# A change to a kernel

A Trainium2 kernel in raw Bass. Each change is traced through the code before it is run; then its result is given, and at the end why.

## The inputs

From the reference program:

~~~python
kernel_name = 'mk_decoder_postln_d1_seqx_r8_3f331e'
~~~

The reference program's inputs, by name, type and shape:

~~~text
x: float32 [4, 512, 128]
ctx_768: float32 [4, 77, 96]
L0_attn_w_x: float32 [128, 128]
L0_attn_b_x: float32 [128]
L0_attn_w_y: float32 [128, 128]
L0_attn_b_y: float32 [128]
L0_attn_conv_w: float32 [4, 128]
L0_attn_conv_b: float32 [128]
L0_attn_gi_w: float32 [128, 128]
L0_attn_gi_b: float32 [128]
L0_attn_ga_w: float32 [128, 128]
L0_attn_ga_b: float32 [128]
L0_attn_a_param: float32 [128]
L0_xattn_Wq: float32 [128, 128]
L0_xattn_bq: float32 [128]
L0_xattn_Wk: float32 [96, 128]
L0_xattn_bk: float32 [128]
L0_xattn_Wv: float32 [96, 128]
L0_xattn_bv: float32 [128]
L0_xattn_Wo: float32 [128, 128]
L0_xattn_bo: float32 [128]
L0_ffn_fc1_A: float32 [32, 128, 64]
L0_ffn_fc1_B: float32 [32, 64, 512]
L0_ffn_fc2_A: float32 [32, 512, 64]
L0_ffn_fc2_B: float32 [32, 64, 128]
L0_ffn_fc1_logits: float32 [32]
L0_ffn_fc2_logits: float32 [32]
~~~

## The kernel

This version passes the check below. Parts that the changes do not touch are left out, as marked.

~~~python
from contextlib import ExitStack
import numpy as np
import concourse.bass as bass
from concourse import mybir
ALU = mybir.AluOpType
ACT = mybir.ActivationFunctionType
F32 = mybir.dt.float32
F32R = mybir.dt.float32r
AX_X = mybir.AxisListType.X
P = 128
B, T, D = 4, 512, 128
TPB = T // P
NT = B * TPB
M, DC = 77, 96
H = 16
HD = D // H
HH = H // 2
HALF = HH * M
NG = H // 4
QUAD = 4 * M
RT = -(-HALF // P)
PADW = RT * P
VC = HD + 1
NP_, R, F = 32, 64, 512
KT = NP_ * R // P
FT = F // P
TW = 4
C_GATE = 8.0
CLAMP = 10000.0
SCALE = float(HD) ** -0.5
EPS = 1e-5
V_CW, V_BX, V_BY, V_CB, V_GIB, V_GAB, V_AP, V_BQ, V_BO, V_N = 0, 4, 5, 6, 7, 8, 9, 10, 11, 12
W_X, W_Y, W_GI, W_GA, W_Q, W_O = range(6)
def build(nc, xT, vecs, wpack, kvpack, logits, a1T, b1, a2T, b2, ident, hmask, vmask, out):
    with ExitStack() as ctx:
        def sb(name, shape, dt=F32):
            return ctx.enter_context(nc.sbuf_tensor(name, shape, dt))
        def sem(name):
            return ctx.enter_context(nc.semaphore(name))
        xc = sb("xc", [P, B, T])
# ... lines 41 to 47 left out
        x2n = aa[:].rearrange("p b (t d) -> p (b t) d", d=D)
        x2T = yy
# ... lines 50 to 52 left out
        idn = sb("idn", [P, P])
# ... lines 54 to 60 left out
        a1 = sb("a1", [P, KT, D])
        b1s = sb("b1s", [P, KT, F])
        a2 = sb("a2", [P, KT, F])
        b2s = sb("b2s", [P, KT, D])
        w1 = sb("w1", [P, F])
        w2 = sb("w2", [P, FT, D])
        kh = sb("kh", [P, B * M], F32R)
        kl = sb("kl", [P, B * M], F32R)
        qh = sb("qh", [P, 2, T], F32R)
        ql = sb("ql", [P, 2, T], F32R)
        qs = sb("qs", [P, 2, NG, T], F32R)
        ks = sb("ks", [P, B, NG, QUAD], F32R)
        vhat = sb("vhat", [P, B, 2, RT, HH, VC])
        late = b1s[:, KT // 2:].rearrange("p k f -> p (k f)")
        zb = [late[:, 0:H * M], b2s[:].rearrange("p k d -> p (k d)")[:, 0:H * M]]
        pb = late[:, H * M:H * M + 2 * PADW].rearrange("p (f c) -> p f c", f=2)
        ptb = late[:, H * M + 2 * PADW:H * M + 4 * PADW].rearrange("p (f c) -> p f c", f=2)
        mx = sb("mx", [P, H])
        mc = sb("mc", [P, H])
        rden = sb("rden", [P, 2, H])
        st = sb("st", [P, 2, TPB, 6])
        mv = sb("mv", [P, 2, TPB, 2])
        ve = sb("ve", [P, 2, TPB])
        rs = sb("rs", [P, 2, TPB])
        nb = sb("nb", [P, 2, TPB])
        st3 = sb("st3", [P, TPB, 6])
        mv3 = sb("mv3", [P, TPB, 2])
        ve3 = sb("ve3", [P, TPB])
        rs3 = sb("rs3", [P, TPB])
# ... lines 90 to 92 left out
        ot = a1[:, 0:2 * TPB].rearrange("p (s t) d -> p s t d", t=TPB)
        rr = a1[:, 2 * TPB:3 * TPB]
        on = a1[:, 3 * TPB:3 * TPB + 2]
        onT = a1[:, 3 * TPB + 2:4 * TPB]
        hT = b1s[:, 0:2 * FT].rearrange("p (s f) t -> p s f t", f=FT)
        ps = ctx.enter_context(nc.psum_tensor("ps", [P, 8, 512], F32))
        bank = [ps[:, i, :] for i in range(8)]
        flat = ps[:].rearrange("p a c -> p (a c)")
        SC = flat[:, 0:H * M]
        PT = flat[:, 3 * 512:3 * 512 + PADW]
        OB, MB, FB = bank[5], bank[6], bank[7]
        ld = {n: sem(f"ld_{n}") for n in ("vec", "x0", "x1", "x2", "x3", "w", "w2", "kv", "lg", "a1",
                                          "b1a", "b1b", "b2", "a2a", "a2b", "id", "hm", "vm")}
        s_const = sem("const_ready")
        s_abs = sem("abs_a_param")
        s_sp_e = sem("softplus_exp")
        s_sp_l = sem("softplus_ln")
# ... lines 110 to 148 left out
        s_w2ps = sem("w2_in_psum")
        s_w2 = sem("w2_ready")
        s_sps = sem("scores_in_psum")
        s_z = sem("shifted_scores")
# ... lines 153 to 155 left out
        s_pt = sem("turned_probs_ready")
        s_o = sem("attention_in_psum")
        s_on = sem("attention_normed")
        s_ontps = sem("attention_turned")
        s_ont = sem("turned_attention_ready")
        s_rps = sem("r2_in_psum")
        s_var = sem("variance_ready")
        s_rstd = sem("rstd_ready")
        s_x2n = sem("ln2_ready")
        s_x2tps = sem("ln2_turned")
        s_x2t = sem("ln2_channel_major")
        s_hps = sem("hidden_in_psum")
        s_h = sem("hidden_ready")
        s_fps = sem("ffn_in_psum")
        s_r3 = sem("r3_ready")
        s_out = sem("output_ready")
        s_st = [sem(f"output_stored_{i}") for i in range(B)]
        s_var3 = sem("variance3_ready")
        s_rstd3 = sem("rstd3_ready")
        s_gin = sem("gated_input")
        s_pad = sem("probs_padding_zeroed")
        s_st2 = sem("ln2_statistics")
        s_dve = sem("vector_step")
        s_pool = sem("pool_step")
        block = ctx.enter_context(nc.Block())
        SLOTS = NT + 7
        def ffn_step(t):
            fb, u = divmod(t - 3, TPB)
            return (fb - 1, u) if 0 <= fb - 1 < B else None
        @block.sync
        def _(sp):
            sp.dma_start(w[:, 0:2], wpack[:, 0:2]).then_inc(ld["w"], 16)
            sp.dma_start(xc[:, 0], xT[:, 0]).then_inc(ld["x0"], 16)
            sp.dma_start(vec[:], vecs).then_inc(ld["vec"], 16)
            sp.dma_start(lg[:], logits.partition_broadcast(P)).then_inc(ld["lg"], 16)
            for b in range(1, B):
                sp.dma_start(xc[:, b], xT[:, b]).then_inc(ld[f"x{b}"], 16)
            sp.dma_start(w[:, 2:6], wpack[:, 2:6]).then_inc(ld["w2"], 16)
            sp.dma_start(kvp[:], kvpack).then_inc(ld["kv"], 16)
            sp.dma_start(vm[:], vmask).then_inc(ld["vm"], 16)
            sp.dma_start(hm[:], hmask).then_inc(ld["hm"], 16)
            sp.dma_start(a1[:], a1T).then_inc(ld["a1"], 16)
            sp.dma_start(idn[:], ident).then_inc(ld["id"], 16)
            sp.dma_start(b1s[:, 0:KT // 2], b1[:, 0:KT // 2]).then_inc(ld["b1a"], 16)
            sp.dma_start(b1s[:, KT // 2:], b1[:, KT // 2:]).then_inc(ld["b1b"], 16)
            sp.wait_ge(s_kh, 1)
            sp.wait_ge(s_kl, 1)
            sp.wait_ge(s_x2, B)
            for i, part in enumerate((kh, kl, kh, kl)):
                for g in range(NG):
                    sp.dma_start(ksr[32 * i:32 * i + 32, g], part[32 * g:32 * g + 32].bitcast(F32)).then_inc(s_kst, 16)
            sp.dma_start(b2s[:], b2).then_inc(ld["b2"], 16)
            sp.dma_start(a2[:, 0:KT // 2], a2T[:, 0:KT // 2]).then_inc(ld["a2a"], 16)
            sp.dma_start(a2[:, KT // 2:], a2T[:, KT // 2:]).then_inc(ld["a2b"], 16)
            for b in range(B):
                sp.wait_ge(s_qh, b + 1)
                sp.wait_ge(s_ql, b + 1)
                if b >= 2:
                    sp.wait_ge(s_sps, TPB * (b - 1))
                for i, part in enumerate((qh, qh, ql, ql)):
                    for g in range(NG):
                        sp.dma_start(qs[32 * i:32 * i + 32, b % 2, g].bitcast(F32),
                                     part[32 * g:32 * g + 32, b % 2].bitcast(F32)).then_inc(s_qs[b % 2], 16)
            for b in range(B):
                sp.wait_ge(s_out, b + 1)
                sp.dma_start(out[b].rearrange("(t p) d -> p t d", p=P), ot[:, b % 2]).then_inc(s_st[b], 16)
            for b in range(B):
                sp.wait_ge(s_st[b], 16)
        @block.tensor
        def _(pe):
# ... lines 226 to 240 left out
            mm(bank[4][:, 0:B * M].rearrange("p (b m) -> p b m", b=B), wk, ctxT[:, :, 0, :],
               start=True, stop=True).then_inc(s_kps, 1)
            pe.wait_ge(ld["w2"], 16)
            for b in range(B):
                for f in range(2):
# ... lines 246 to 248 left out
                    for i in range(RT):
                        at = (i * P) % M
                        last = mm(bank[5 + n % 2][:, i * HH * HD:(i + 1) * HH * HD], ctxr[:, b, at:at + P],
                                  wv[:, f * HH * HD:(f + 1) * HH * HD], start=True, stop=True)
                    last.then_inc(s_vps, 1)
                pe.wait_ge(s_x2, b + 1)
                if b == 0:
                    pe.wait_ge(s_x1, B)
                if b >= 2:
                    pe.wait_ge(s_gx, b - 1)
                mm(bank[b % 2], w[:, W_GI], x2[:, b], start=True, stop=True).then_inc(s_gxps, 1)
                if b == 0:
                    pe.wait_ge(s_y, B)
                if b >= 2:
                    pe.wait_ge(s_ga, b - 1)
                mm(bank[2 + b % 2], w[:, W_GA], x2[:, b], start=True, stop=True).then_inc(s_gaps, 1)
            pe.wait_ge(s_a1w, 1)
            for k in range(KT):
                if k % (KT // 2) == 0:
                    pe.wait_ge(ld["b1a" if k == 0 else "b1b"], 16)
                last = mm(FB, a1[:, k], b1s[:, k], start=(k == 0), stop=(k == KT - 1))
            last.then_inc(s_w1ps, 1)
            def w2_chunk(j):
                if j == 0:
                    pe.wait_ge(s_w1, 1)
                    pe.wait_ge(s_b2w, 1)
                    pe.wait_ge(ld["a2a"], 16)
                    pe.wait_ge(ld["a2b"], 16)
                else:
                    pe.wait_ge(s_w2, j)
                for k in range(KT):
                    last = mm(FB[:, 0:D], a2[:, k, j * P:(j + 1) * P], b2s[:, k], start=(k == 0), stop=(k == KT - 1))
                last.then_inc(s_w2ps, 1)
            def turn_r1(b):
                pe.wait_ge(s_r1, b + 1)
                if b == 0:
                    pe.wait_ge(ld["id"], 16)
                    pe.wait_ge(s_ga, B)
                    pe.wait_ge(s_kh, 1)
                    pe.wait_ge(s_kl, 1)
                if b >= 2:
                    pe.wait_ge(s_x1n, b - 1)
                for i in range(TPB):
                    last = nc.tensor.transpose(bank[3 + b % 2][:, i * P:(i + 1) * P],
                                               xc[:, b, i * P:(i + 1) * P], idn[:])
                last.then_inc(s_r1ps, 1)
            def turn_ln1(b):
                pe.wait_ge(s_x1n, b + 1)
                if b == 0:
                    pe.wait_ge(s_vhat, 2 * B)
                if b >= 1:
                    pe.wait_ge(s_x1b, b)
                for i in range(TPB):
                    last = nc.tensor.transpose(OB[:, i * P:(i + 1) * P], x1n[:, b * TPB + i], idn[:])
                last.then_inc(s_x1tps, 1)
            def project_q(b):
                pe.wait_ge(s_x1t, b + 1)
                if b >= 1:
                    pe.wait_ge(s_ql, b)
                mm(MB, w[:, W_Q], x2[:, b], start=True, stop=True).then_inc(s_qps, 1)
            turn_r1(0)
            w2_chunk(0)
            turn_ln1(0)
            turn_r1(1)
            project_q(0)
            w2_chunk(1)
            turn_ln1(1)
            turn_r1(2)
            project_q(1)
            w2_chunk(2)
            turn_ln1(2)
            turn_r1(3)
            project_q(2)
            w2_chunk(3)
            turn_ln1(3)
            project_q(3)
            def scores(t):
                b = t // TPB
                if t == 0:
                    pe.wait_ge(s_ks, 1)
                    pe.wait_ge(s_gx, B)
                if t % TPB == 0:
                    pe.wait_ge(s_qs[b % 2], 16 * 4 * NG * (b // 2 + 1))
                if t >= 1:
                    pe.wait_ge(s_z, t)
                for g in range(NG):
                    lo = g * QUAD
                    while lo < (g + 1) * QUAD:
                        hi = min((g + 1) * QUAD, (lo // 512 + 1) * 512)
                        last = mm(SC[:, lo:hi], qs[:, b % 2, g, (t % TPB) * P:(t % TPB + 1) * P],
                                  ks[:, b, g, lo - g * QUAD:hi - g * QUAD], start=True, stop=True)
                        lo = hi
                last.then_inc(s_sps, 1)
            def turn_probs(t, f):
                n = 2 * t + f
                pe.wait_ge(s_p, n + 1)
                if n == 0:
                    pe.wait_ge(s_x1n, B)
                    pe.wait_ge(s_pad, 1)
                else:
                    pe.wait_ge(s_pt, n)
                for i in range(RT):
                    last = nc.tensor.transpose(PT[:, i * P:(i + 1) * P], pb[:, f, i * P:(i + 1) * P], idn[:])
                last.then_inc(s_ptps, 1)
            def weigh_values(t, f):
                pe.wait_ge(s_pt, 2 * t + f + 1)
                if t == 0 and f == 0:
                    pe.wait_ge(s_x1b, B)
                if t >= 1 and f == 0:
                    pe.wait_ge(s_on, t)
                for i in range(RT):
                    last = mm(OB[:, f * HH * VC:(f + 1) * HH * VC], ptb[:, f, i * P:(i + 1) * P],
                              vhat[:, t // TPB, f, i].rearrange("p h c -> p (h c)"),
                              start=(i == 0), stop=(i == RT - 1))
                last.then_inc(s_o, 1)
            def turn_attention(t):
                pe.wait_ge(s_on, t + 1)
                if t == 0:
                    pe.wait_ge(s_ql, B)
                else:
                    pe.wait_ge(s_x2n, t)
                nc.tensor.transpose(MB[:, 0:P], on[:, t % 2], idn[:]).then_inc(s_ontps, 1)
            def project(t):
                c = slice((t % TPB) * P, (t % TPB + 1) * P)
                pe.wait_ge(s_ont, t + 1)
                mm(MB[:, P:2 * P], xc[:, t // TPB, c], idn[:], start=True, stop=False)
                mm(MB[:, P:2 * P], onT[:, t % 2], w[:, W_O], start=False, stop=True).then_inc(s_rps, 1)
            def ffn_turn(b):
                pe.wait_ge(s_x2n, TPB * (b + 1))
                if b == 0:
                    pe.wait_ge(s_w2, FT)
                else:
                    pe.wait_ge(s_r3, b)
                for i in range(TPB):
                    last = nc.tensor.transpose(FB[:, i * P:(i + 1) * P], x2n[:, b * TPB + i], idn[:])
                last.then_inc(s_x2tps, 1)
            def ffn_hidden(b, j):
                if j == 0:
                    pe.wait_ge(s_x2t, b + 1)
                else:
                    pe.wait_ge(s_h, FT * b + j)
                mm(FB, w1[:, j * P:(j + 1) * P], x2T[:, b % 2], start=True, stop=True).then_inc(s_hps, 1)
            def ffn_out(b, tiles):
                if 0 in tiles:
                    pe.wait_ge(s_h, FT * (b + 1))
                for i in tiles:
                    for j in range(FT):
                        last = mm(FB[:, i * P:(i + 1) * P], hT[:, b % 2, j, i * P:(i + 1) * P], w2[:, j],
                                  start=(j == 0), stop=(j == FT - 1))
                if TPB - 1 in tiles:
                    last.then_inc(s_fps, 1)
            scores(0)
            for t in range(SLOTS):
                fs = ffn_step(t)
                def fill(i):
                    if not fs:
                        return
                    b, u = fs
                    if u == 0 and i == 3:
                        ffn_turn(b)
                    elif u == 1:
                        ffn_hidden(b, i)
                    elif u == 2 and i in (0, 2):
                        ffn_out(b, [i // 2])
                    elif u == 3 and i in (0, 2):
                        ffn_out(b, [2 + i // 2])
                attend = 1 <= t <= NT
                after = 2 <= t < NT + 2
                if attend:
                    turn_probs(t - 1, 0)
                fill(0)
                if after:
                    turn_attention(t - 2)
                if attend:
                    turn_probs(t - 1, 1)
                    weigh_values(t - 1, 0)
                fill(1)
                if after:
                    project(t - 2)
                if attend:
                    weigh_values(t - 1, 1)
                fill(2)
                if t + 1 < NT:
                    scores(t + 1)
                fill(3)
        @block.scalar
        def _(act):
            def col(c):
                return vec[:, c:c + 1]
            fn = nc.scalar.activation
            act.wait_ge(s_abs, 1)
            fn(spt[:, 1:2], spt[:, 0:1], ACT.Exp, scale=-1.0).then_inc(s_sp_e, 1)
            act.wait_ge(s_lmax, 1)
            for i in range(2):
                last = fn(lg[:, i], lg[:, i], ACT.Exp, bias=lgm[:, i:i + 1], accum_out=lgs[:, i:i + 1])
            last.then_inc(s_lexp, 1)
            act.wait_ge(s_sp_e, 1)
            fn(spt[:, 2:3], spt[:, 1:2], ACT.Ln, bias=1.0).then_inc(s_sp_l, 1)
            act.wait_ge(s_const, 2)
            for b in range(B):
                act.wait_ge(s_x1ps, b + 1)
                fn(x1p[:, b, TW - 1:], bank[b % 2], ACT.Identity, bias=col(V_BX)).then_inc(s_x1, 1)
                act.wait_ge(s_yps, b + 1)
                fn(yy[:, b], bank[2 + b % 2], ACT.Gelu, bias=col(V_BY)).then_inc(s_y, 1)
                act.wait_ge(s_x1, b + 1)
                fn(x2[:, b], x1p[:, b, 0:T], ACT.Identity, scale=col(V_CW), bias=col(V_CB)).then_inc(s_tap0, 1)
            act.wait_ge(s_kps, 1)
            fn(kh[:], bank[4][:, 0:B * M], ACT.Identity, scale=SCALE).then_inc(s_kh, 1)
            for b in range(B):
                act.wait_ge(s_gxps, b + 1)
                fn(gx[:, b], bank[b % 2], ACT.Sigmoid, bias=col(V_GIB)).then_inc(s_gx, 1)
                act.wait_ge(s_gaps, b + 1)
                fn(aa[:, b], bank[2 + b % 2], ACT.Sigmoid, bias=col(V_GAB)).then_inc(s_ga, 1)
            act.wait_ge(s_nsp, 1)
            for b in range(B):
# ... lines 464 to 466 left out
            for b in range(B):
                act.wait_ge(s_u, b + 1)
                fn(uu[:, b], uu[:, b], ACT.Relu, scale=-1.0, bias=1.0).then_inc(s_um, 1)
                act.wait_ge(s_um, b + 1)
                fn(uu[:, b], uu[:, b], ACT.Sqrt).then_inc(s_mult, 1)
            act.wait_ge(s_w1ps, 1)
            nc.scalar.copy(w1[:], FB).then_inc(s_w1, 1)
            def take_w2(j):
                act.wait_ge(s_w2ps, j + 1)
                nc.scalar.copy(w2[:, j], FB[:, 0:D]).then_inc(s_w2, 1)
            def ln1(b):
                act.wait_ge(s_rstd, b + 1)
                if b == KSR0 // (TPB * D):
                    act.wait_ge(s_ks, 1)
                for i in range(TPB):
                    last = fn(x1n[:, b * TPB + i], bank[3 + b % 2][:, i * P:(i + 1) * P], ACT.Identity,
                              scale=rs[:, b % 2, i:i + 1], bias=nb[:, b % 2, i:i + 1])
                last.then_inc(s_x1n, 1)
            def take_ln1(b):
                act.wait_ge(s_x1tps, b + 1)
                nc.scalar.copy(x2[:, b], OB).then_inc(s_x1t, 1)
                fn(xc[:, b], OB, ACT.Identity, bias=col(V_BO)).then_inc(s_x1b, 1)
            def take_q(b):
                act.wait_ge(s_qps, b + 1)
                if b >= 2:
                    act.wait_ge(s_qs[b % 2], 16 * 4 * NG)
                fn(qh[:, b % 2], MB, ACT.Identity, bias=col(V_BQ)).then_inc(s_qh, 1)
            for b in range(B):
                ln1(b)
                take_w2(b)
                take_ln1(b)
                take_q(b)
            def probs(t, f):
                n = 2 * t + f
                act.wait_ge(s_zc, t + 1)
                if n >= 2:
                    act.wait_ge(s_ptps, n - 1)
                fn(pb[:, f, 0:HALF], zb[t % 2][:, f * HALF:(f + 1) * HALF], ACT.Exp).then_inc(s_p, 1)
            def take_probs(t, f):
                n = 2 * t + f
                act.wait_ge(s_ptps, n + 1)
                if n >= 2:
                    act.wait_ge(s_o, n - 1)
                nc.scalar.copy(ptb[:, f], PT).then_inc(s_pt, 1)
            def take_attention(t):
                act.wait_ge(s_ontps, t + 1)
                nc.scalar.copy(onT[:, t % 2], MB[:, 0:P]).then_inc(s_ont, 1)
            def ln2(t):
                act.wait_ge(s_rstd, B + t + 1)
                fn(x2n[:, t], MB[:, P:2 * P], ACT.Identity, scale=rs[:, t % 2, 0:1],
                   bias=nb[:, t % 2, 0:1]).then_inc(s_x2n, 1)
            def hidden(b, j):
                if b >= 2 and j == 0:
                    act.wait_ge(s_fps, b - 1)
                act.wait_ge(s_hps, FT * b + j + 1)
                fn(hT[:, b % 2, j], FB, ACT.Gelu_apprx_tanh).then_inc(s_h, 1)
            for t in range(SLOTS):
                attend = 1 <= t <= NT
                fs = ffn_step(t)
                hid = fs and fs[1] == 1
                if 3 <= t < NT + 3:
                    ln2(t - 3)
                if attend:
                    probs(t - 1, 0)
                    probs(t - 1, 1)
                if hid:
                    hidden(fs[0], 0)
                if attend:
                    take_probs(t - 1, 0)
                if hid:
                    hidden(fs[0], 1)
                if 2 <= t < NT + 2:
                    take_attention(t - 2)
                if attend:
                    take_probs(t - 1, 1)
                if hid:
                    hidden(fs[0], 2)
                    hidden(fs[0], 3)
                if fs and fs[1] == 0:
                    b = fs[0]
                    act.wait_ge(s_x2tps, b + 1)
                    nc.scalar.copy(x2T[:, b % 2], FB).then_inc(s_x2t, 1)
        @block.vector
        def _(dve):
            steps = [0]
            def step(ins):
                steps[0] += 1
                ins.then_inc(s_dve, 1)
                dve.wait_ge(s_dve, steps[0])
# ... lines 556 to 561 left out
            step(v.tensor_reduce(lgm[:], lg[:], AX_X, ALU.max))
            v.tensor_scalar(lgm[:], lgm[:], -1.0, None, ALU.mult).then_inc(s_lmax, 1)
            dve.wait_ge(s_lexp, 1)
            step(v.reciprocal(lgs[:], lgs[:]))
            hp = P // 2
            for i in range(2):
                for q in range(2):
                    last = v.tensor_scalar(wsel[q * hp:(q + 1) * hp, i],
                                           lg[q * hp:(q + 1) * hp, i].rearrange("p (k q) -> p q k", q=2)[:, q],
                                           lgs[q * hp:(q + 1) * hp, i:i + 1], None, ALU.mult)
            last.then_inc(s_wsel, 1)
            dve.wait_ge(s_sp_l, 1)
            step(v.scalar_tensor_tensor(spt[:, 3:4], vec[:, V_AP:V_AP + 1], 0.0, spt[:, 2:3], ALU.max, ALU.add))
            step(v.tensor_scalar(spt[:, 4:5], spt[:, 3:4], -C_GATE, None, ALU.mult))
            v.tensor_scalar(spt[:, 5:6], spt[:, 3:4], -2.0 * C_GATE, None, ALU.mult).then_inc(s_nsp, 1)
            def v_heads(n):
                b, f = divmod(n, 2)
                dve.wait_ge(s_vps, n + 1)
                v.tensor_copy(vhat[:, b, f, :, :, HD:VC], vm[:].unsqueeze(3))
                v.tensor_tensor(vhat[:, b, f, :, :, 0:HD].rearrange("p i h c -> p (i h) c"),
                                bank[5 + n % 2][:, 0:RT * HH * HD].rearrange("p (n c) -> p n c", c=HD),
                                vm[:].rearrange("p i h -> p (i h)").unsqueeze(2).to_broadcast([P, RT * HH, HD]),
                                ALU.mult).then_inc(s_vhat, 1)
# ... lines 585 to 600 left out
            def gate_input(b):
                dve.wait_ge(s_gx, b + 1)
                v.tensor_tensor(gx[:, b], gx[:, b], x2[:, b], ALU.mult).then_inc(s_gin, 1)
            def recur(b):
                dve.wait_ge(s_mult, b + 1)
                dve.wait_ge(s_a, b + 1)
                v.memset(aa[:, b, 0:1], 0.0)
                step(v.memset(uu[:, b, 0:1], 1.0))
                dve.wait_ge(s_gin, b + 1)
                step(v.tensor_tensor(gx[:, b], gx[:, b], uu[:, b], ALU.mult))
                step(v.tensor_tensor_scan(uu[:, b], aa[:, b], gx[:, b], 0.0, ALU.mult, ALU.add))
                dve.wait_ge(s_y, b + 1)
                step(v.tensor_tensor(yy[:, b], yy[:, b], uu[:, b], ALU.mult))
                v.tensor_tensor(xc[:, b], xc[:, b], yy[:, b], ALU.add).then_inc(s_r1, 1)
            def stats(src, slot, n):
                for i in range(n):
                    ins = v.bn_stats(st[:, slot, i], src(i))
                step(ins)
                for i in range(n):
                    ins = v.bn_aggr(mv[:, slot, i], st[:, slot, i])
                ins.then_inc(s_var, 1)
            def ln1_stats(b):
                dve.wait_ge(s_r1ps, b + 1)
                if b >= 2:
                    dve.wait_ge(s_x1n, b - 1)
                stats(lambda i: bank[3 + b % 2][:, i * P:(i + 1) * P], b % 2, TPB)
            def q_low(b):
                dve.wait_ge(s_qh, b + 1)
                if b >= 2:
                    dve.wait_ge(s_qs[b % 2], 16 * 4 * NG)
                v.scalar_tensor_tensor(ql[:, b % 2], MB, vec[:, V_BQ:V_BQ + 1], qh[:, b % 2].bitcast(F32), ALU.add,
                                       ALU.subtract).then_inc(s_ql, 1)
            for b in range(B):
                gate_input(b)
            recur(0)
            ln1_stats(0)
            recur(1)
            q_low(0)
            ln1_stats(1)
            recur(2)
            q_low(1)
            ln1_stats(2)
            recur(3)
            q_low(2)
            ln1_stats(3)
            q_low(3)
            def shift_scores(t, between):
                dve.wait_ge(s_sps, t + 1)
                sc = SC.rearrange("p (h m) -> p h m", m=M)
                step(v.tensor_reduce(mx[:], sc, AX_X, ALU.max))
                step(v.tensor_scalar(mc[:], mx[:], CLAMP, -CLAMP, ALU.min, ALU.max))
                if t == 1:
                    dve.wait_ge(s_w2, FT)
                if t >= 2:
                    dve.wait_ge(s_p, 2 * (t - 1))
                v.scalar_tensor_tensor(zb[t % 2].rearrange("p (h m) -> p h m", m=M), sc, -CLAMP,
                                       mc[:].unsqueeze(2).to_broadcast([P, H, M]),
                                       ALU.max, ALU.subtract).then_inc(s_z, 1)
                between()
                dve.wait_ge(s_z, t + 1)
                v.tensor_scalar(zb[t % 2], zb[t % 2], 0.0, None, ALU.min).then_inc(s_zc, 1)
            def norm_heads(t):
                dve.wait_ge(s_o, 2 * (t + 1))
                if t >= 2:
                    dve.wait_ge(s_ontps, t - 1)
                o = OB[:, 0:H * VC].rearrange("p (h c) -> p h c", c=VC)
                step(v.reciprocal(rden[:, t % 2], o[:, :, HD]))
                v.tensor_tensor(on[:, t % 2].rearrange("p (h c) -> p h c", c=HD), o[:, :, 0:HD],
                                rden[:, t % 2].unsqueeze(2).to_broadcast([P, H, HD]), ALU.mult).then_inc(s_on, 1)
            def ln2_stats(t):
                dve.wait_ge(s_rps, t + 1)
                if t < 2:
                    dve.wait_ge(s_x1n, B)
                v.bn_stats(st[:, t % 2, 0], MB[:, P:2 * P]).then_inc(s_st2, 1)
            def ln2_mean(t):
                dve.wait_ge(s_st2, t + 1)
                if t >= 2:
                    dve.wait_ge(s_rstd, B + t - 1)
                v.bn_aggr(mv[:, t % 2, 0], st[:, t % 2, 0]).then_inc(s_var, 1)
            def ln3_sum(b):
                dve.wait_ge(s_fps, b + 1)
                if b >= 1:
                    dve.wait_ge(s_out, b)
                v.tensor_tensor(rr.rearrange("p t d -> p (t d)"), FB,
                                x2n[:, b * TPB:(b + 1) * TPB].rearrange("p t d -> p (t d)"),
                                ALU.add).then_inc(s_r3, 1)
            def ln3(b):
                dve.wait_ge(s_r3, b + 1)
                for i in range(TPB):
                    ins = v.bn_stats(st3[:, i], rr[:, i])
                step(ins)
                for i in range(TPB):
                    ins = v.bn_aggr(mv3[:, i], st3[:, i])
                ins.then_inc(s_var3, 1)
                dve.wait_ge(s_rstd3, b + 1)
                if b >= 2:
                    dve.wait_ge(s_st[b - 2], 16)
                for i in range(TPB):
                    ins = v.tensor_scalar(ot[:, b % 2, i], rr[:, i], mv3[:, i, 0:1], rs3[:, i:i + 1],
                                          ALU.subtract, ALU.mult)
                ins.then_inc(s_out, 1)
            for t in range(SLOTS + 1):
                fs = ffn_step(t - 1)
                if fs and fs[1] == 3:
                    ln3_sum(fs[0])
                after = 2 <= t < NT + 2
                if after:
                    norm_heads(t - 2)
                def between():
                    if after:
                        ln2_stats(t - 2)
                if t < NT:
                    shift_scores(t, between)
                else:
                    between()
                if after:
                    ln2_mean(t - 2)
                if fs and fs[1] == 3:
                    ln3(fs[0])
        @block.gpsimd
        def _(pool):
            g = nc.gpsimd
            g.memset(x1p[:, :, 0:TW - 1], 0.0).then_inc(s_const, 1)
            pool.wait_ge(s_wsel, 1)
            pool.wait_ge(ld["a1"], 16)
            g.tensor_tensor(a1[:], a1[:], wsel[:, 0, :].unsqueeze(2).to_broadcast([P, KT, D]),
                            ALU.mult).then_inc(s_a1w, 1)
            pool.wait_ge(s_kst, 16 * 4 * NG)
            pool.wait_ge(ld["hm"], 16)
            for b in range(B):
                for gr in range(NG):
                    last = g.tensor_tensor(ks[:, b, gr].rearrange("p (h m) -> p h m", m=M),
                                           ksr[:, gr, b * M:(b + 1) * M].unsqueeze(1).to_broadcast([P, 4, M]),
                                           hm[:].unsqueeze(2).to_broadcast([P, 4, M]), ALU.mult)
            last.then_inc(s_ks, 1)
            pool.wait_ge(ld["b2"], 16)
            g.tensor_tensor(b2s[:], b2s[:], wsel[:, 1, :].unsqueeze(2).to_broadcast([P, KT, D]),
                            ALU.mult).then_inc(s_b2w, 1)
            steps = [0]
            def step(ins):
                steps[0] += 1
                ins.then_inc(s_pool, 1)
                pool.wait_ge(s_pool, steps[0])
            def root(n, slot, width):
                pool.wait_ge(s_var, n + 1)
                step(g.tensor_scalar(ve[:, slot, 0:width], mv[:, slot, 0:width, 1], EPS, 1.0, ALU.add, ALU.mult))
                step(g.tensor_tensor(rs[:, slot, 0:width], ve[:, slot, 0:width], mhalf[:, 0:width], ALU.pow))
                step(g.tensor_tensor(ve[:, slot, 0:width], mv[:, slot, 0:width, 0], rs[:, slot, 0:width], ALU.mult))
                g.tensor_scalar(nb[:, slot, 0:width], ve[:, slot, 0:width], 0.0, -1.0, ALU.add,
                                ALU.mult).then_inc(s_rstd, 1)
            def root3(b):
                pool.wait_ge(s_var3, b + 1)
                step(g.tensor_scalar(ve3[:], mv3[:, :, 1], EPS, 1.0, ALU.add, ALU.mult))
                g.tensor_tensor(rs3[:], ve3[:], mhalf[:], ALU.pow).then_inc(s_rstd3, 1)
            pool.wait_ge(s_w1ps, 1)
            g.memset(pb[:, :, HALF:PADW], 0.0).then_inc(s_pad, 1)
            pool.wait_ge(s_const, 2)
            for b in range(B):
                root(b, b % 2, TPB)
            for t in range(SLOTS + 1):
                if 2 <= t < NT + 2:
                    root(B + t - 2, t % 2, 1)
                fs = ffn_step(t - 1)
                if fs and fs[1] == 3:
                    root3(fs[0])
def kernel(x, ctx_768, L0_attn_w_x, L0_attn_b_x, L0_attn_w_y, L0_attn_b_y, L0_attn_conv_w, L0_attn_conv_b,
           L0_attn_gi_w, L0_attn_gi_b, L0_attn_ga_w, L0_attn_ga_b, L0_attn_a_param, L0_xattn_Wq, L0_xattn_bq,
           L0_xattn_Wk, L0_xattn_bk, L0_xattn_Wv, L0_xattn_bv, L0_xattn_Wo, L0_xattn_bo, L0_ffn_fc1_A,
           L0_ffn_fc1_B, L0_ffn_fc2_A, L0_ffn_fc2_B, L0_ffn_fc1_logits, L0_ffn_fc2_logits):
    import concourse.bacc as bacc
    from concourse.bass_utils import run_bass_kernel_spmd
    c = np.ascontiguousarray
    a = {}
    a["xT"] = c(np.transpose(x, (2, 0, 1)))
    a["vecs"] = c(np.stack([*L0_attn_conv_w, L0_attn_b_x, L0_attn_b_y, L0_attn_conv_b, L0_attn_gi_b,
                            L0_attn_ga_b, L0_attn_a_param, L0_xattn_bq, L0_xattn_bo], axis=1))
    a["wpack"] = c(np.stack([L0_attn_w_x, L0_attn_w_y, L0_attn_gi_w, L0_attn_ga_w, L0_xattn_Wq, L0_xattn_Wo],
                            axis=1))
    ctxT = np.transpose(ctx_768, (2, 0, 1))
    ctxT = np.concatenate([ctxT, ctxT, ctxT], axis=2).reshape(DC, B * 3 * M)
    ctxT = np.concatenate([ctxT, np.ones((1, B * 3 * M), np.float32)], axis=0)
    wkv = np.concatenate([np.concatenate([L0_xattn_Wk, L0_xattn_bk[None]], axis=0),
                          np.concatenate([L0_xattn_Wv, L0_xattn_bv[None]], axis=0)], axis=1)
    a["kvpack"] = c(np.concatenate([ctxT, wkv], axis=1))
    a["logits"] = c(np.stack([L0_ffn_fc1_logits, L0_ffn_fc2_logits]))
    a["a1T"] = c(np.transpose(np.transpose(L0_ffn_fc1_A, (0, 2, 1)).reshape(KT, P, D), (1, 0, 2)))
    a["b1"] = c(np.transpose(L0_ffn_fc1_B.reshape(KT, P, F), (1, 0, 2)))
    a["a2T"] = c(np.transpose(np.transpose(L0_ffn_fc2_A, (0, 2, 1)).reshape(KT, P, F), (1, 0, 2)))
    a["b2"] = c(np.transpose(L0_ffn_fc2_B.reshape(KT, P, D), (1, 0, 2)))
    a["ident"] = np.eye(P, dtype=np.float32)
    a["hmask"] = c(np.tile(np.repeat(np.eye(4, dtype=np.float32), HD, axis=0), (4, 1)))
    row = np.arange(PADW)
    a["vmask"] = c(np.transpose((row[:, None] // M == np.arange(HH)[None]).astype(np.float32).reshape(RT, P, HH),
                                (1, 0, 2)))
    nc = bacc.Bacc("TRN2", target_bir_lowering=False, num_devices=1)
    names = ["xT", "vecs", "wpack", "kvpack", "logits", "a1T", "b1", "a2T", "b2", "ident", "hmask", "vmask"]
    arrays = {f"in_{n}": a[n] for n in names}
    args = [nc.dram_tensor(f"in_{n}", a[n].shape, F32, kind="ExternalInput").ap() for n in names]
    out = nc.dram_tensor("out", (B, T, D), F32, kind="ExternalOutput").ap()
    build(nc, *args, out)
    r = run_bass_kernel_spmd(nc, [arrays], core_ids=[0])
    return r.results[0]["out"]
~~~

## The check

Each version is built for the chip and then run in the instruction-level simulator with its race detector on. The run must end, and the outputs must be finite and agree with the reference within bounds. A version can fail by a data race, a semaphore race, a deadlock, NaN or inf, wrong values, a read of memory that it has not written, or a refusal by the build. The simulator fills memory that was never written with NaN and refuses most reads of bytes that still belong to an earlier tile.

## Change 1, to the kernel above

~~~diff
--- before.py
+++ after.py
@@ -71,8 +71,9 @@
         qs = sb("qs", [P, 2, NG, T], F32R)
         ks = sb("ks", [P, B, NG, QUAD], F32R)
         vhat = sb("vhat", [P, B, 2, RT, HH, VC])
+        z2 = a1[:].rearrange("p k d -> p (k d)")
         late = b1s[:, KT // 2:].rearrange("p k f -> p (k f)")
-        zb = [late[:, 0:H * M], b2s[:].rearrange("p k d -> p (k d)")[:, 0:H * M]]
+        zb = [late[:, 0:H * M], z2[:, 0:H * M]]
         pb = late[:, H * M:H * M + 2 * PADW].rearrange("p (f c) -> p f c", f=2)
         ptb = late[:, H * M + 2 * PADW:H * M + 4 * PADW].rearrange("p (f c) -> p f c", f=2)
         mx = sb("mx", [P, H])
@@ -100,6 +101,7 @@
         flat = ps[:].rearrange("p a c -> p (a c)")
         SC = flat[:, 0:H * M]
         PT = flat[:, 3 * 512:3 * 512 + PADW]
+        TA = H * VC
         OB, MB, FB = bank[5], bank[6], bank[7]
         ld = {n: sem(f"ld_{n}") for n in ("vec", "x0", "x1", "x2", "x3", "w", "w2", "kv", "lg", "a1",
                                           "b1a", "b1b", "b2", "a2a", "a2b", "id", "hm", "vm")}
@@ -178,10 +180,7 @@
         s_dve = sem("vector_step")
         s_pool = sem("pool_step")
         block = ctx.enter_context(nc.Block())
-        SLOTS = NT + 7
-        def ffn_step(t):
-            fb, u = divmod(t - 3, TPB)
-            return (fb - 1, u) if 0 <= fb - 1 < B else None
+        SLOTS = NT + 3
         @block.sync
         def _(sp):
             sp.dma_start(w[:, 0:2], wpack[:, 0:2]).then_inc(ld["w"], 16)
@@ -268,17 +267,19 @@
                     pe.wait_ge(ld["b1a" if k == 0 else "b1b"], 16)
                 last = mm(FB, a1[:, k], b1s[:, k], start=(k == 0), stop=(k == KT - 1))
             last.then_inc(s_w1ps, 1)
-            def w2_chunk(j):
-                if j == 0:
+            def w2_part(t):
+                j, q = divmod(t, 4)
+                if t == 0:
                     pe.wait_ge(s_w1, 1)
                     pe.wait_ge(s_b2w, 1)
                     pe.wait_ge(ld["a2a"], 16)
                     pe.wait_ge(ld["a2b"], 16)
-                else:
+                elif q == 0:
                     pe.wait_ge(s_w2, j)
-                for k in range(KT):
+                for k in range(q * KT // 4, (q + 1) * KT // 4):
                     last = mm(FB[:, 0:D], a2[:, k, j * P:(j + 1) * P], b2s[:, k], start=(k == 0), stop=(k == KT - 1))
-                last.then_inc(s_w2ps, 1)
+                if q == 3:
+                    last.then_inc(s_w2ps, 1)
             def turn_r1(b):
                 pe.wait_ge(s_r1, b + 1)
                 if b == 0:
@@ -307,21 +308,12 @@
                     pe.wait_ge(s_ql, b)
                 mm(MB, w[:, W_Q], x2[:, b], start=True, stop=True).then_inc(s_qps, 1)
             turn_r1(0)
-            w2_chunk(0)
-            turn_ln1(0)
             turn_r1(1)
-            project_q(0)
-            w2_chunk(1)
-            turn_ln1(1)
-            turn_r1(2)
-            project_q(1)
-            w2_chunk(2)
-            turn_ln1(2)
-            turn_r1(3)
-            project_q(2)
-            w2_chunk(3)
-            turn_ln1(3)
-            project_q(3)
+            for b in range(B):
+                turn_ln1(b)
+                project_q(b)
+                if b + 2 < B:
+                    turn_r1(b + 2)
             def scores(t):
                 b = t // TPB
                 if t == 0:
@@ -356,6 +348,7 @@
                     pe.wait_ge(s_x1b, B)
                 if t >= 1 and f == 0:
                     pe.wait_ge(s_on, t)
+                    pe.wait_ge(s_ont, t)
                 for i in range(RT):
                     last = mm(OB[:, f * HH * VC:(f + 1) * HH * VC], ptb[:, f, i * P:(i + 1) * P],
                               vhat[:, t // TPB, f, i].rearrange("p h c -> p (h c)"),
@@ -363,74 +356,75 @@
                 last.then_inc(s_o, 1)
             def turn_attention(t):
                 pe.wait_ge(s_on, t + 1)
+                nc.tensor.transpose(OB[:, TA:TA + P], on[:, t % 2], idn[:]).then_inc(s_ontps, 1)
+            def project(t):
+                c = slice((t % TPB) * P, (t % TPB + 1) * P)
                 if t == 0:
                     pe.wait_ge(s_ql, B)
                 else:
                     pe.wait_ge(s_x2n, t)
-                nc.tensor.transpose(MB[:, 0:P], on[:, t % 2], idn[:]).then_inc(s_ontps, 1)
-            def project(t):
-                c = slice((t % TPB) * P, (t % TPB + 1) * P)
                 pe.wait_ge(s_ont, t + 1)
-                mm(MB[:, P:2 * P], xc[:, t // TPB, c], idn[:], start=True, stop=False)
-                mm(MB[:, P:2 * P], onT[:, t % 2], w[:, W_O], start=False, stop=True).then_inc(s_rps, 1)
+                mm(MB[:, 0:P], xc[:, t // TPB, c], idn[:], start=True, stop=False)
+                mm(MB[:, 0:P], onT[:, t % 2], w[:, W_O], start=False, stop=True).then_inc(s_rps, 1)
+            scores(0)
+            for t in range(SLOTS):
+                attend = 1 <= t <= NT
+                after = 2 <= t < NT + 2
+                if t == 0:
+                    w2_part(0)
+                if after:
+                    turn_attention(t - 2)
+                if attend:
+                    turn_probs(t - 1, 0)
+                if after:
+                    project(t - 2)
+                if attend:
+                    turn_probs(t - 1, 1)
+                    weigh_values(t - 1, 0)
+                    weigh_values(t - 1, 1)
+                if t + 1 < NT:
+                    scores(t + 1)
+                    w2_part(t + 1)
             def ffn_turn(b):
-                pe.wait_ge(s_x2n, TPB * (b + 1))
                 if b == 0:
                     pe.wait_ge(s_w2, FT)
-                else:
-                    pe.wait_ge(s_r3, b)
+                if b >= 1:
+                    pe.wait_ge(s_x2t, b)
+                pe.wait_ge(s_x2n, TPB * (b + 1))
                 for i in range(TPB):
                     last = nc.tensor.transpose(FB[:, i * P:(i + 1) * P], x2n[:, b * TPB + i], idn[:])
                 last.then_inc(s_x2tps, 1)
             def ffn_hidden(b, j):
                 if j == 0:
                     pe.wait_ge(s_x2t, b + 1)
+                if b == 0:
+                    pe.wait_ge(s_pt, 2 * NT)
+                    pe.wait_ge(s_z, NT)
                 else:
-                    pe.wait_ge(s_h, FT * b + j)
-                mm(FB, w1[:, j * P:(j + 1) * P], x2T[:, b % 2], start=True, stop=True).then_inc(s_hps, 1)
-            def ffn_out(b, tiles):
-                if 0 in tiles:
-                    pe.wait_ge(s_h, FT * (b + 1))
-                for i in tiles:
+                    pe.wait_ge(s_h, FT * (b - 1) + j + 1)
+                mm(bank[j], w1[:, j * P:(j + 1) * P], x2T[:, b % 2], start=True, stop=True).then_inc(s_hps, 1)
+            def ffn_out(b):
+                o = bank[4 + b % 2]
+                if b < 2:
+                    pe.wait_ge(s_on, NT)
+                    pe.wait_ge(s_ont, NT)
+                else:
+                    pe.wait_ge(s_r3, b - 1)
+                pe.wait_ge(s_h, FT * (b + 1))
+                for i in range(TPB):
                     for j in range(FT):
-                        last = mm(FB[:, i * P:(i + 1) * P], hT[:, b % 2, j, i * P:(i + 1) * P], w2[:, j],
+                        last = mm(o[:, i * P:(i + 1) * P], hT[:, b % 2, j, i * P:(i + 1) * P], w2[:, j],
                                   start=(j == 0), stop=(j == FT - 1))
-                if TPB - 1 in tiles:
-                    last.then_inc(s_fps, 1)
-            scores(0)
-            for t in range(SLOTS):
-                fs = ffn_step(t)
-                def fill(i):
-                    if not fs:
-                        return
-                    b, u = fs
-                    if u == 0 and i == 3:
-                        ffn_turn(b)
-                    elif u == 1:
-                        ffn_hidden(b, i)
-                    elif u == 2 and i in (0, 2):
-                        ffn_out(b, [i // 2])
-                    elif u == 3 and i in (0, 2):
-                        ffn_out(b, [2 + i // 2])
-                attend = 1 <= t <= NT
-                after = 2 <= t < NT + 2
-                if attend:
-                    turn_probs(t - 1, 0)
-                fill(0)
-                if after:
-                    turn_attention(t - 2)
-                if attend:
-                    turn_probs(t - 1, 1)
-                    weigh_values(t - 1, 0)
-                fill(1)
-                if after:
-                    project(t - 2)
-                if attend:
-                    weigh_values(t - 1, 1)
-                fill(2)
-                if t + 1 < NT:
-                    scores(t + 1)
-                fill(3)
+                last.then_inc(s_fps, 1)
+            ffn_turn(0)
+            for j in range(FT):
+                ffn_hidden(0, j)
+            for b in range(B):
+                if b + 1 < B:
+                    ffn_turn(b + 1)
+                    for j in range(FT):
+                        ffn_hidden(b + 1, j)
+                ffn_out(b)
         @block.scalar
         def _(act):
             def col(c):
@@ -493,7 +487,6 @@
                 fn(qh[:, b % 2], MB, ACT.Identity, bias=col(V_BQ)).then_inc(s_qh, 1)
             for b in range(B):
                 ln1(b)
-                take_w2(b)
                 take_ln1(b)
                 take_q(b)
             def probs(t, f):
@@ -510,42 +503,35 @@
                 nc.scalar.copy(ptb[:, f], PT).then_inc(s_pt, 1)
             def take_attention(t):
                 act.wait_ge(s_ontps, t + 1)
-                nc.scalar.copy(onT[:, t % 2], MB[:, 0:P]).then_inc(s_ont, 1)
+                nc.scalar.copy(onT[:, t % 2], OB[:, TA:TA + P]).then_inc(s_ont, 1)
             def ln2(t):
                 act.wait_ge(s_rstd, B + t + 1)
-                fn(x2n[:, t], MB[:, P:2 * P], ACT.Identity, scale=rs[:, t % 2, 0:1],
+                fn(x2n[:, t], MB[:, 0:P], ACT.Identity, scale=rs[:, t % 2, 0:1],
                    bias=nb[:, t % 2, 0:1]).then_inc(s_x2n, 1)
-            def hidden(b, j):
-                if b >= 2 and j == 0:
-                    act.wait_ge(s_fps, b - 1)
-                act.wait_ge(s_hps, FT * b + j + 1)
-                fn(hT[:, b % 2, j], FB, ACT.Gelu_apprx_tanh).then_inc(s_h, 1)
             for t in range(SLOTS):
                 attend = 1 <= t <= NT
-                fs = ffn_step(t)
-                hid = fs and fs[1] == 1
-                if 3 <= t < NT + 3:
-                    ln2(t - 3)
                 if attend:
                     probs(t - 1, 0)
                     probs(t - 1, 1)
-                if hid:
-                    hidden(fs[0], 0)
+                if 2 <= t < NT + 2:
+                    take_attention(t - 2)
+                if t >= 3:
+                    ln2(t - 3)
                 if attend:
                     take_probs(t - 1, 0)
-                if hid:
-                    hidden(fs[0], 1)
-                if 2 <= t < NT + 2:
-                    take_attention(t - 2)
-                if attend:
                     take_probs(t - 1, 1)
-                if hid:
-                    hidden(fs[0], 2)
-                    hidden(fs[0], 3)
-                if fs and fs[1] == 0:
-                    b = fs[0]
-                    act.wait_ge(s_x2tps, b + 1)
-                    nc.scalar.copy(x2T[:, b % 2], FB).then_inc(s_x2t, 1)
+                if t % 4 == 3 and t < NT:
+                    take_w2(t // 4)
+            for b in range(B):
+                act.wait_ge(s_x2tps, b + 1)
+                if b >= 2:
+                    act.wait_ge(s_hps, FT * (b - 1))
+                nc.scalar.copy(x2T[:, b % 2], FB).then_inc(s_x2t, 1)
+                if b >= 2:
+                    act.wait_ge(s_fps, b - 1)
+                for j in range(FT):
+                    act.wait_ge(s_hps, FT * b + j + 1)
+                    fn(hT[:, b % 2, j], bank[j], ACT.Gelu_apprx_tanh).then_inc(s_h, 1)
         @block.vector
         def _(dve):
             steps = [0]
@@ -633,24 +619,22 @@
             for b in range(B):
                 gate_input(b)
             recur(0)
+            recur(1)
             ln1_stats(0)
-            recur(1)
+            recur(2)
+            ln1_stats(1)
             q_low(0)
-            ln1_stats(1)
-            recur(2)
+            recur(3)
+            ln1_stats(2)
             q_low(1)
-            ln1_stats(2)
-            recur(3)
+            ln1_stats(3)
             q_low(2)
-            ln1_stats(3)
             q_low(3)
             def shift_scores(t, between):
                 dve.wait_ge(s_sps, t + 1)
                 sc = SC.rearrange("p (h m) -> p h m", m=M)
                 step(v.tensor_reduce(mx[:], sc, AX_X, ALU.max))
                 step(v.tensor_scalar(mc[:], mx[:], CLAMP, -CLAMP, ALU.min, ALU.max))
-                if t == 1:
-                    dve.wait_ge(s_w2, FT)
                 if t >= 2:
                     dve.wait_ge(s_p, 2 * (t - 1))
                 v.scalar_tensor_tensor(zb[t % 2].rearrange("p (h m) -> p h m", m=M), sc, -CLAMP,
@@ -671,38 +655,13 @@
                 dve.wait_ge(s_rps, t + 1)
                 if t < 2:
                     dve.wait_ge(s_x1n, B)
-                v.bn_stats(st[:, t % 2, 0], MB[:, P:2 * P]).then_inc(s_st2, 1)
+                v.bn_stats(st[:, t % 2, 0], MB[:, 0:P]).then_inc(s_st2, 1)
             def ln2_mean(t):
                 dve.wait_ge(s_st2, t + 1)
                 if t >= 2:
                     dve.wait_ge(s_rstd, B + t - 1)
                 v.bn_aggr(mv[:, t % 2, 0], st[:, t % 2, 0]).then_inc(s_var, 1)
-            def ln3_sum(b):
-                dve.wait_ge(s_fps, b + 1)
-                if b >= 1:
-                    dve.wait_ge(s_out, b)
-                v.tensor_tensor(rr.rearrange("p t d -> p (t d)"), FB,
-                                x2n[:, b * TPB:(b + 1) * TPB].rearrange("p t d -> p (t d)"),
-                                ALU.add).then_inc(s_r3, 1)
-            def ln3(b):
-                dve.wait_ge(s_r3, b + 1)
-                for i in range(TPB):
-                    ins = v.bn_stats(st3[:, i], rr[:, i])
-                step(ins)
-                for i in range(TPB):
-                    ins = v.bn_aggr(mv3[:, i], st3[:, i])
-                ins.then_inc(s_var3, 1)
-                dve.wait_ge(s_rstd3, b + 1)
-                if b >= 2:
-                    dve.wait_ge(s_st[b - 2], 16)
-                for i in range(TPB):
-                    ins = v.tensor_scalar(ot[:, b % 2, i], rr[:, i], mv3[:, i, 0:1], rs3[:, i:i + 1],
-                                          ALU.subtract, ALU.mult)
-                ins.then_inc(s_out, 1)
-            for t in range(SLOTS + 1):
-                fs = ffn_step(t - 1)
-                if fs and fs[1] == 3:
-                    ln3_sum(fs[0])
+            for t in range(SLOTS):
                 after = 2 <= t < NT + 2
                 if after:
                     norm_heads(t - 2)
@@ -715,8 +674,27 @@
                     between()
                 if after:
                     ln2_mean(t - 2)
-                if fs and fs[1] == 3:
-                    ln3(fs[0])
+            for b in range(B):
+                dve.wait_ge(s_fps, b + 1)
+                if b >= 1:
+                    dve.wait_ge(s_out, b)
+                v.tensor_tensor(rr.rearrange("p t d -> p (t d)"), bank[4 + b % 2],
+                                x2n[:, b * TPB:(b + 1) * TPB].rearrange("p t d -> p (t d)"),
+                                ALU.add).then_inc(s_r3, 1)
+                dve.wait_ge(s_r3, b + 1)
+                for i in range(TPB):
+                    ins = v.bn_stats(st3[:, i], rr[:, i])
+                step(ins)
+                for i in range(TPB):
+                    ins = v.bn_aggr(mv3[:, i], st3[:, i])
+                ins.then_inc(s_var3, 1)
+                dve.wait_ge(s_rstd3, b + 1)
+                if b >= 2:
+                    dve.wait_ge(s_st[b - 2], 16)
+                for i in range(TPB):
+                    ins = v.tensor_scalar(ot[:, b % 2, i], rr[:, i], mv3[:, i, 0:1], rs3[:, i:i + 1],
+                                          ALU.subtract, ALU.mult)
+                ins.then_inc(s_out, 1)
         @block.gpsimd
         def _(pool):
             g = nc.gpsimd
@@ -757,12 +735,10 @@
             pool.wait_ge(s_const, 2)
             for b in range(B):
                 root(b, b % 2, TPB)
-            for t in range(SLOTS + 1):
-                if 2 <= t < NT + 2:
-                    root(B + t - 2, t % 2, 1)
-                fs = ffn_step(t - 1)
-                if fs and fs[1] == 3:
-                    root3(fs[0])
+            for t in range(NT):
+                root(B + t, t % 2, 1)
+            for b in range(B):
+                root3(b)
 def kernel(x, ctx_768, L0_attn_w_x, L0_attn_b_x, L0_attn_w_y, L0_attn_b_y, L0_attn_conv_w, L0_attn_conv_b,
            L0_attn_gi_w, L0_attn_gi_b, L0_attn_ga_w, L0_attn_ga_b, L0_attn_a_param, L0_xattn_Wq, L0_xattn_bq,
            L0_xattn_Wk, L0_xattn_bk, L0_xattn_Wv, L0_xattn_bv, L0_xattn_Wo, L0_xattn_bo, L0_ffn_fc1_A,
~~~

### Trace

1. Hunks in order.
 - `zb[1]` moves from `b2s` to `z2`, a view of `a1`. `TA = H * VC` is added.
 - `SLOTS` becomes `NT + 3` and `ffn_step` goes.
 - `w2_chunk` becomes `w2_part(t)`, a quarter of an FB group per slot.
 - The prelude order on PE changes (`turn_r1`, `turn_ln1`, `project_q`).
 - `weigh_values` gains a wait on `s_ont`. The attention transpose moves from MB to `OB[:, TA:TA + P]`, and the projection to `MB[:, 0:P]`.
 - The FFN leaves the slots for a tail over banks 0-3, 4/5 and FB.
 - ACT is reordered: `take_w2` in slots with `t % 4 == 3`, FFN tail after.
 - DVE: prelude reordered, the `s_w2` wait at t == 1 removed, LN3 in a tail.
 - Pool: all `root`, then all `root3`.

2. `zb[1]` in `a1`. It spans 16*77 = 1232 floats, so k below 9.625 of 16. `on` is k 12-13 and `onT` k 14-15, so neither overlaps; `ot` (0-7) and `rr` (8-11) do. Can the first write, in `shift_scores(1)`, overtake the w1 matmuls reading `a1`? DVE waits `s_sps` 2. PE issues scores(1) after `w2_part(0)`, which waited `s_w1`, which ACT raised after `s_w1ps`. That is ordered. The late end: `rr` and `ot` are written after `s_fps`, which follows `turn_probs` waiting `s_p` up to 32, so probs(15) has finished reading `zb[1]`. Closed.

3. Removed wait `dve.wait_ge(s_w2, FT)`. It guarded `b2s`, read by the w2 matmuls. No buffer of the attention lies in `b2s` any more, so w2 may read it through slot 14. Is `late` (`zb[0]`, `pb`, `ptb`) safe at t = 0, now that no w2_chunk precedes scores(0)? ACT waits `s_w1ps` before ln1, PE waits `s_x1n` before scores(0), and DVE waits `s_sps`. Ordered.

4. Prelude. PE: r1(0), r1(1), ln1(0), q(0), r1(2), ln1(1), q(1), r1(3), ln1(2), q(2), ln1(3), q(3). DVE: recur 0, 1, stats 0, recur 2, stats 1, q_low 0, recur 3, stats 2, q_low 1, stats 3, q_low 2, q_low 3.
 - r1(1) needs `s_r1` 2: recur(1) now precedes stats 0, so there is no cycle.
 - stats 2 needs r1(2), after q(0), which needs `s_x1t` 1 and so ln1(0); stats 0 is done.
 - q_low 1 needs `s_qh` 2: q(1) waits `s_ql` 1, met. Stats 3 needs r1(3), after q(1): met.
 - q_low 2 waits `s_qs[0]` 256, from SP batch 0, which needs `s_qh` and `s_ql` at 1.
 Bank reuse: r1(2) waits `s_x1n` 1, so ACT and DVE have both left bank 3. The buffers behind `x1n` are in left-out lines, but the recurrences only move earlier relative to ln1. No deadlock shows.

5. w2 quarters. t = 0 does k 0-3 with start at k = 0; t = 3 does k 12-15 and raises `s_w2ps` 1, issued in slot 2. Do starts of other groups destroy the open sum? The Trainium skill's PSUM page says a first matmul clears bits only over its own 2 KiB bank and the quadrants written; during attention nothing else writes bank 7. `w2_part(4)`, at the end of slot 3, waits `s_w2` 1 from `take_w2(0)`, last in ACT's slot 3. Does that ACT slot need PE work past this point? It needs turn_probs(2,*) and weigh(1,*), all earlier. Last: part 15 in slot 14, `take_w2(3)` in slot 15. Closed.

6. OB sharing. `OB[:, 144:272]` lies beyond the 144 attention columns, in the same bank, so engines must be kept apart by time. turn_attention(t) waits `s_on` t+1, so DVE's reads are over. ACT's copy waits `s_ontps`. The next PE write to the bank is weigh(t+1, 0), with `pe.wait_ge(s_ont, t)` in its own index, so it follows the copy. DVE's next read waits `s_o` after that. The transpose clears bank bits, but both weigh groups are complete and their values already consumed. No collision.

7. Slot cycle, slot 3. PE: turn_attention(1), turn_probs(2,0), project(1), turn_probs(2,1), weighs, scores(4). ACT: probs(2), take_attention(1), ln2(0), take_probs. project(1) waits `s_x2n` 1 and `s_ont` 2, both before ACT's take_probs. ln2(0) waits `s_rstd` 5, from ln2_mean(0) in DVE slot 2. probs(2) waits `s_zc` 3, behind ln2_stats(0), which needs project(0) in slot 2. scores(4) waits `s_z` 4, raised before `between`. Each chain steps backward. At the end, project(15) is in slot 17 and ln2(15) in ACT slot 18; SLOTS = 19 covers it.

8. MB. project(t) waits `s_x2n` t, after ACT's read, and DVE's bn_stats precedes through `s_st2`, `s_var`, `s_rstd`. project(0) waits `s_ql` 4. Slot reuse of `rs`/`nb`: root(B+t) follows `s_var`, hence project(t), hence ln2(t-1), past ln2(t-2). `onT[t % 2]` is rewritten after turn_attention(t), whose `s_on` follows DVE's `s_rps` wait for project(t-2). Ordered.

9. FFN tail. PE: turn0, hid0, turn1, hid1, out0, turn2, hid2, out1, turn3, hid3, out2, out3.
 - hid(0, j) writes banks 0-3: `s_z` 16 frees SC, `s_pt` 32 frees PT. hid(1, j) waits `s_h` j+1, hid(2, j) waits 5+j.
 - FB: turn(b) waits `s_x2t` b; turn0 waits `s_w2` 4.
 - out0 uses bank 4 (PT's tail, freed by `s_pt`), out1 bank 5 (`s_on`, `s_ont` 16); out2 waits `s_r3` 1.
 - ACT b = 2 waits `s_hps` 4 for `x2T[0]` and `s_fps` 1 for `hT[0]`; out0 precedes turn2. At b = 3, `s_fps` 2 is out1, before turn3.
 - `hT` is `b1s` k 0-7, clear of `late`.
 No cycle, no open overlap.

10. LN3 tail and counts. `rr` waits `s_out` b, `ot` waits `s_st[b-2]`, `mv3` follows `s_out`. Pool's 16 roots need `s_var` 5 to 20 and root3 needs `s_var3` 1 to 4, none produced ahead of a missing root. Each progress semaphore touched has one incrementing engine, in program order. New operands are bank-sized or smaller, and Pool gets no PSUM operand.

11. Weighing. The riskiest new access is the transpose into bank 5 beside the attention sums, closed by `pe.wait_ge(s_ont, t)` together with `s_on`. Next is `zb[1]` over `a1`, closed by `s_w1` and `s_sps`. No fault was found; residual doubt lies in the aliases of the left-out lines. The forecast is a pass.

Verdict before the run: it passes the check (chance of passing: 88 in 100).

### Result

The version passed the check.

## Why change 1 passed

A near version deadlocked:

~~~text
DeadlockException: Deadlock detected!
simulate(): machine quiescent with 27 timeline(s) still parked — deadlock:
  core 0 I-1303: parked on SemWait { wait: SyncWait { sync_type: semaphore, id: 148, ant_name: Some("q_in_psum"), wait_mode: sem_ge_imm, wait_value: Some(1), wait_reg: None }, receive_overhead_ns: 8 }
  core 0 I-1763: parked on SemWait { wait: SyncWait { sync_type: semaphore, id: 149, ant_name: Some("q_high_ready"), wait_mode: sem_ge_imm, wait_value: Some(1), wait_reg: None }, receive_overhead_ns: 7 }
[cut]
~~~

From that version to this one:

~~~diff
--- before.py
+++ after.py
@@ -312,7 +312,7 @@
             for b in range(B):
                 turn_ln1(b)
+                project_q(b)
                 if b + 2 < B:
                     turn_r1(b + 2)
-                project_q(b)
             def scores(t):
                 b = t // TPB
@@ -521,6 +521,6 @@
                     take_probs(t - 1, 0)
                     take_probs(t - 1, 1)
-                if t % 4 == 0 and 0 < t <= NT:
-                    take_w2(t // 4 - 1)
+                if t % 4 == 3 and t < NT:
+                    take_w2(t // 4)
             for b in range(B):
                 act.wait_ge(s_x2tps, b + 1)
@@ -620,14 +620,14 @@
                 gate_input(b)
             recur(0)
+            recur(1)
             ln1_stats(0)
-            recur(1)
+            recur(2)
+            ln1_stats(1)
             q_low(0)
-            ln1_stats(1)
-            recur(2)
+            recur(3)
+            ln1_stats(2)
             q_low(1)
-            ln1_stats(2)
-            recur(3)
+            ln1_stats(3)
             q_low(2)
-            ln1_stats(3)
             q_low(3)
             def shift_scores(t, between):
~~~

The weak place is the in-order cycle between Tensor, Scalar and Vector in the prelude. `turn_r1(2)` waits for `s_r1` 3, raised by `recur(2)`; `q_low(0)` waits for `s_qh` 1, which needs `project_q(0)`.

The near version had both orders unfavourable: Tensor put `turn_r1(2)` before `project_q(0)`, and Vector put `q_low(0)` before `recur(2)`. Scalar then parks on `q_in_psum` 1 (I-1303) and Vector on `q_high_ready` 1 (I-1763). The message names no engine: the code places these two waits, and Sync waits for `s_qh` 1 as well. The Tensor wait that completes the cycle is not in the printed part of the message. By the code it is the one on `s_r1`: Scalar reaches `take_q(0)` only after `turn_ln1(0)`, Tensor's next item is `turn_r1(2)`, and its other wait, `s_x1n` 1, is already met.

The passing version has `project_q(b)` ahead of `turn_r1(b + 2)`, and `recur(2)` ahead of `q_low(0)`. By the code either move alone breaks this cycle (not run).

A second cycle, not run because the first came earlier, is removed by `if t % 4 == 3 and t < NT:`. Tensor's `w2_part(4)`, at the end of slot 3, waits for `s_w2` 1. With `t % 4 == 0`, `take_w2(0)` would sit last in Scalar's slot 4, behind `take_attention(2)`, which needs the transpose of Tensor's slot 4.

The deciding rule comes from the code: each block meets its waits in program order, so the wait graph across blocks must have no cycle.

On a chip. No chip run of this version is shown, and a pass in the simulator leaves that open.

The trace in hindsight. The forecast was right. 

Step 4 decided the prelude: it wrote out both new orders, with q(0) before r1(2) and recur 2 before q_low 0, and ran the q side. It never tested r1(2)'s wait for `s_r1` 3 in words, which is the edge of the near version's cycle. Step 5 did rule out the second cycle, by placing `take_w2(0)` in Scalar's slot 3 before part 4 needs it. The closing step ranked bank 5 and `zb[1]` as riskiest and left the prelude order out.

Step 4's remark on the buffers behind `x1n` rested on left-out lines; the clean run settles that doubt for the simulator only.

To carry over. When work is reordered on several in-order engines, list each engine's new sequence and, for every wait, check that its producer does not sit behind a wait that needs the waiter's own later work. Do the same where an evacuation is moved to another loop slot.
